# Gated cross-attention, then a top-2 routed mixture of expert feed-forward layers

A Trainium2 kernel in raw Bass, and a series of changes to it. Each change is traced through the code, then its result is given.

The attention part runs over the batches with fast settings and, if a check sets `bad`, again with slow ones; it stores its result to `out` and the normalised tokens to `xn_dram`. The routed part works on `TILES` tiles of 128 slots sorted by expert: GpSimd gathers token rows into the `xg` ring, the tensor engine transposes and multiplies, and the scalar and vector engines form the hidden values. `weigh` on the scalar engine scales each result into a ring of `TR` = 4 `yo` buffers, and GpSimd scatter-adds each buffer into `out`, with `s_yo`, `s_add`, `s_landed` and the `turns` table ordering these steps. `W` holds `EB` = 4 experts; the scalar engine loads the first two, the sync engine the rest, one expert after another, with `s_wr` counting landed pieces. `table` gives each tile the `s_wr` count that its expert needs, and `weights_of` turns that count into the offset in `W`.

## The inputs

The reference program's inputs, by name, type and shape:

~~~text
x: float32 [8, 256, 512]
ctx_2048: float32 [8, 256, 512]
g_xattn: float32 [1]
g_ffn: float32 [1]
L0_xattn_Wq: float32 [256, 256]
L0_xattn_bq: float32 [256]
L0_xattn_Wk: float32 [256, 256]
L0_xattn_bk: float32 [256]
L0_xattn_Wv: float32 [256, 256]
L0_xattn_bv: float32 [256]
L0_xattn_Wo: float32 [256, 256]
L0_xattn_bo: float32 [256]
L0_ffn_gate_w: float32 [12, 512]
L0_ffn_w1: float32 [12, 320, 512]
L0_ffn_w2: float32 [12, 512, 320]
L0_ffn_w3: float32 [12, 320, 512]
~~~

## The kernel

This version passes the check below. Parts that the changes do not touch are left out, as marked.

~~~python
from contextlib import ExitStack
import concourse.bass as bass
from concourse import mybir
ALU = mybir.AluOpType
ACT = mybir.ActivationFunctionType
AX_X = mybir.AxisListType.X
F32 = mybir.dt.float32
F16 = mybir.dt.float16
I32 = mybir.dt.int32
U32 = mybir.dt.uint32
U16 = mybir.dt.uint16
P = 128
EPS = 1e-5
class At:
    def __init__(self, i, mul, add):
        self.i, self.mul, self.add = i, mul, add
    def value(self, k=1, c=0):
        if self.i is None:
            return k * self.add + c
        return self.i * (k * self.mul) + (k * self.add + c)
    def before(self, n):
        return At(self.i, self.mul, self.add - n)
def wait(eng, sem, at, k, c=0, alone=None):
    if at.i is None and k * at.add + c <= 0:
        return
    assert k * at.add + c > 0, "a wait against nothing in a loop's first round"
    value = at.value(k, c)
    if alone is not None and at.i is not None:
        value = eng.to_reg(value)
        eng.wait_ge(alone, 1)
    eng.wait_ge(sem, value)
class Signals:
    def __init__(self, sem):
# ... lines 34 to 66 left out
def flamingo_kernel(nc, x, ctx_in, g_xattn, g_ffn, WqT, bq, WkT, bk, WvT, bv, WoT, bo, gateT, wall, out):
    B, C, T = x.shape
    H, DK = 16, C // 16
    CT, TT = C // P, T // P
    NE = gateT.shape[1]
    WCOL = wall.shape[2]
    FT = 3
    F = (WCOL - FT * T) // (2 * TT)
    assert -(-F // P) == FT
    FL = F - (FT - 1) * P
    TOP = 2
    TOK = B * C
    NT = TOK // P
    TILES = (TOP * TOK + NE * (P - 1)) // P
    SCALE = DK ** -0.5
    ZW = H * T // P
    G = H // 2
    SHIFT = 64.0
    PARTS = 3
    GROUPS, GH = H // 4, 4
    RING = 4
    UM = H * TT // 2
    Z_LEAST, Z_MOST = 1e-20, 1e30
    HOT = TOP * NT // 4
    LO = 2048.0
    TR = 4
    LAG = 2
    DEEP = 3
    PIECES = 4
    EB = 4
    HB = 2 * (FT - 1) + 1
    assert 2 * FL == P
    W2 = TT * 2 * F
    WS, HS = 256.0, 16.0
    WQ = WCOL // 4
    q_dram = nc.dram_tensor("q_parts", [2, C, T], F16).ap()
    k_dram = nc.dram_tensor("k_parts", [2, C, T], F16).ap()
    z_dram = nc.dram_tensor("inverse_sums", [GH, GROUPS, T], F32).ap()
    shift_dram = nc.dram_tensor("shift_rows", [H, T], F16).ap()
    xn_dram = nc.dram_tensor("tokens_normed", [TOK, 2 * T], F16).ap()
    w_dram = nc.dram_tensor("weight_parts", [NE, P, 2, WCOL], F16).ap()
# ... lines 108 to 111 left out
    with top:
        def sb(name, shape, dt=F32, stack=top):
            return stack.enter_context(nc.sbuf_tensor(name, shape, dt))
        def sem(name):
            return top.enter_context(nc.semaphore(name))
# ... lines 117 to 142 left out
        Q = [sb(f"Q{i}", [P, G, T], F16, att) for i in range(2)]
        K = [sb(f"K{i}", [P, G, T], F16, att) for i in range(2)]
        V = [sb(f"V{i}", [P, TT, H, 2 * DK], F32, att) for i in range(2)]
# ... lines 146 to 176 left out
        W = sb("W", [P, EB * 2 * WCOL], F16)
# ... lines 178 to 208 left out
        w_lo = sb("w_lo", [P, TOP * NT], F16)
        slot_tok = sb("slot_tok", [P, TILES], U32)
        slot_out = sb("slot_out", [P, TILES], U32)
        slot_w = sb("slot_w", [P, TILES])
        slot_pad = sb("slot_pad", [P, TILES])
        spare = sb("spare", [P, 2])
        le = sb("le", [P, TILES, NE])
        et_f = sb("et_f", [P, TILES])
        table = sb("table", [P, TILES + NE], U16)
        et_c = sb("et_c", [P, TILES])
        turned = sb("turned", [P, 2, TILES])
        unused = sb("unused", [P, TILES])
        turns = sb("turns", [P, TILES], U16)
        xg = [sb(f"xg{i}", [P, 2 * T], F16) for i in range(TR)]
        xT = [sb(f"xT{i}", [P, 2 * TT, P], F16) for i in range(2)]
        act1 = [sb(f"act1_{i}", [P, F]) for i in range(2)]
        hh = [sb(f"hh{i}", [P, F]) for i in range(2)]
        hs = [sb(f"hs{i}", [P, 2 * F], F16) for i in range(2)]
        hT = [sb(f"hT{i}", [P, HB, P], F16) for i in range(2)]
        yo = [sb(f"yo{i}", [P, T]) for i in range(TR)]
        S = [top.enter_context(nc.psum_tensor(f"S{i}", [P, 2 * T], F32)) for i in range(2)]
        O = [top.enter_context(nc.psum_tensor(f"O{i}", [P, T], F32)) for i in range(2)]
        MA = top.enter_context(nc.psum_tensor("MA", [P, T], F32))
        MC = top.enter_context(nc.psum_tensor("MC", [P, T], F32))
# ... lines 233 to 247 left out
        s_done = sem("s_done")
        def both_runs(eng, attention):
            attention(eng, fast, False)
            eng.wait_ge(s_bad, 1)
            with eng.If(eng.value_load(bad[0:1, 0:1], min_val=0, max_val=1) > 0):
                attention(eng, slow, True)
# ... lines 254 to 268 left out
        A_USES = {n: k for k, n in enumerate(("k0", "k1", "q0", "q1", "v0", "v1"))}
        C_USES = {n: k for k, n in enumerate(("o0", "o1", "t0", "t1", "lg", "lt"))}
        NA, NCU = len(A_USES), len(C_USES)
        EXTRA = {3: "k0", 4: "k1", 5: "q0", 7: "q1", 8: "o0", 9: "v0", 10: "o1", 11: "v1", 12: "t0", 13: "t1",
                 14: "lg", 15: "lt"}
        ON_AT, XN2_AT, SPLIT_AT = 6, 11, 6
        OZ = 16 * 4 * GH
        VS = GROUPS * TT
        def quarters(t):
# ... lines 278 to 288 left out
            return [(v, experts[n // 4], n % 4) for n, v in enumerate(steps)]
        def slots(eng, slot):
            slot(eng, At(None, 0, 0), 0, True, False, False)
            slot(eng, At(None, 0, 1), 1, True, True, False)
            with eng.Fori(0, (B - 2) // 2) as i:
                slot(eng, At(i, 2, 2), 0, True, True, True)
                slot(eng, At(i, 2, 3), 1, True, True, True)
            slot(eng, At(None, 0, B), 0, False, True, True)
            slot(eng, At(None, 0, B + 1), 1, False, False, True)
# ... lines 298 to 318 left out
        s_y = sem("s_y")
        s_yo = sem("s_yo")
        def tiles(eng, step):
            first = TR - 1
            rounds = (TILES - first - 1) // TR
            for n in range(first):
                step(eng, At(None, 0, n), n)
            with eng.Fori(0, rounds) as i:
                for n in range(first, first + TR):
                    step(eng, At(i, TR, n), n)
            for n in range(first + rounds * TR, TILES):
                step(eng, At(None, 0, n), n)
        def load_expert(eng, e):
            flat = w_dram[e].rearrange("p h n -> p (h n)")
            step = 2 * WCOL // PIECES
            for n in range(PIECES):
                at = (e % EB) * 2 * WCOL + n * step
                eng.dma_start(W[:, at:at + step], flat[:, n * step:(n + 1) * step]).then_inc(s_wr, 16)
        s_add = [sem(f"s_add{i}") for i in range(TR)]
        s_turns = sem("s_turns")
        s_landed = sem("s_landed")
        s_stored = sem("s_stored")
        s_spare = sem("s_spare")
        ranks, hots = [0], []
        block = top.enter_context(nc.Block())
        @block.sync
        def _(sp):
            sp.dma_start(w4[:, 0, :, :], WkT.rearrange("(k p) n -> p k n", p=P)).then_inc(s_const, 16)
            def attention(sp, g, guard):
                sp.sem_inc(g.oz, 16)
                sp.sem_inc(g.xnst, 16)
                def load_batch(b, par):
                    sp.dma_start(ctx_sb[par][:, :, :],
                                 c_v[bass.ds(b.value(), 1)].rearrange("b p m t -> p (b m) t")).then_inc(g.xc, 16)
                    sp.dma_start(res[:, bass.ds(b.value(CT * T), CT * T)].rearrange("p (m t) -> p m t", m=CT),
                                 x_v[bass.ds(b.value(), 1)].rearrange("b p m t -> p (b m) t")).then_inc(g.xc, 16)
                def slot(sp, t, par, a, b_, c):
                    if b_ and guard:
# ... lines 357 to 405 left out
                    if c:
                        bc = t.before(2)
                        wait(sp, g.c_free, bc, NCU, C_USES["o1"] + 2, s_bog)
                        sp.dma_start(out_v[bass.ds(bc.value(), 1)].rearrange("b p m t -> p (b m) t"),
                                     res[:, bass.ds(bc.value(CT * T), CT * T)].rearrange("p (m t) -> p m t", m=CT))\
                            .then_inc(g.outst, 16)
                        wait(sp, g.x2l, bc, 1, 1, s_bog)
                        dst = xn_dram[bass.ds(bc.value(C), C)].rearrange("(m p) (h t) -> p h m t", p=P, h=2)
                        sp.dma_start(dst, xs2[:, :, :, :]).then_inc(g.xnst, 16)
                slots(sp, slot)
                sp.wait_ge(g.xnst, 16 * B + 16)
                sp.wait_ge(g.outst, 16 * B)
            both_runs(sp, attention)
            sp.sem_inc(s_stored, 1)
            sp.wait_ge(s_pool_c, 5)
            for n in range(TT):
# ... lines 422 to 424 left out
            for e in range(EB // 2, NE):
                if e == EB:
                    sp.wait_ge(s_table, 2)
                if e >= EB:
                    end = sp.value_load(table[0:1, TILES + e - EB:TILES + e - EB + 1], min_val=1,
                                        max_val=TILES + 1)
                    sp.wait_ge(s_y, end)
                if e == NE - 1:
                    for n in range(2):
                        sp.wait_ge(s_wst[n], 16 * 2 * NE)
                sp.wait_ge(s_wr, 16 * PIECES * e)
                load_expert(sp, e)
            sp.wait_ge(s_wr, 16 * PIECES * NE)
        @block.gpsimd
        def _(pool):
            pool.memset(ident[:, :], 0.0).then_inc(s_pool_c, 1)
            pool.memset(ones[:, :], 1.0).then_inc(s_pool_c, 1)
            pool.memset(neg_half[:, :], -0.5).then_inc(s_pool_c, 1)
            pool.wait_ge(s_pool_c, 3)
            pool.affine_select(out=ident[:, :], in_=ident[:, :], compare_op=ALU.not_equal, fill=1.0, base=0,
                               pattern=[[-1, P]], channel_multiplier=1).then_inc(s_pool_c, 1)
            pool.affine_select(out=below[:, :], in_=ones[:, :], compare_op=ALU.is_gt, fill=0.0, base=0,
                               pattern=[[1, P]], channel_multiplier=-1).then_inc(s_pool_c, 1)
            pool.wait_ge(s_pool_c, 5)
# ... lines 449 to 459 left out
                def lo_part(b, parts, f, hi, lo):
                    wait(pool, hi, b, 1, 1)
                    pool.tensor_tensor(parts[:, 1], f[:, :, :], parts[:, 0], ALU.subtract).then_inc(lo, 1)
# ... lines 463 to 482 left out
                        wait(pool, g.x2h, bc, 1, 1)
                        pool.tensor_tensor(xs2[:, 1], xn2[:, :, :], xs2[:, 0], ALU.subtract).then_inc(g.x2l, 1)
                slots(pool, slot)
            both_runs(pool, attention)
            pool.wait_ge(s_hot, 1)
            for n, values in enumerate((w_hi, w_lo)):
                pool.tensor_tensor(til_w[:, :, n, :], til_tok[:, :, 0, :],
                                   values[:, :].unsqueeze(2).to_broadcast([P, TOP * NT, TILES]), ALU.mult)\
                    .then_inc(s_tilw, 1)
            pool.sem_inc(s_landed, TR)
            pool.wait_ge(s_tok, 1)
            def gather(j):
                if j >= TR:
                    pool.wait_ge(s_xt, j - TR + 1)
                pool.indirect_dma_start(out=xg[j % TR][:, :], out_offset=None, in_=xn_dram[:, :],
                                        in_offset=bass.IndirectOffsetOnAxis(ap=slot_tok[:, j:j + 1], axis=0))\
                    .then_inc(s_xg[j % TR], 16)
            def add(j):
                if j >= DEEP:
                    pool.wait_ge(s_add[(j - DEEP) % TR], 16 * ((j - DEEP) // TR + 1))
                    pool.sem_inc(s_landed, 1)
                if 1 <= j < TR + DEEP - 1:
                    pool.wait_ge(s_yo, j + 1)
                    pool.wait_ge(s_add[(j - 1) % TR], 16 * ((j - 1) // TR + 1))
                elif j >= 1:
                    turn = pool.value_load(turns[0:1, j:j + 1], min_val=0, max_val=3)
                    behind1 = pool.to_reg((turn & 1) * 16 + 16 * ((j - 1) // TR))
                    behind2 = pool.to_reg((turn & 2) * 8 + 16 * ((j - 2) // TR))
                    pool.wait_ge(s_yo, j + 1)
                    pool.wait_ge(s_add[(j - 1) % TR], behind1)
                    pool.wait_ge(s_add[(j - 2) % TR], behind2)
                else:
                    pool.wait_ge(s_yo, 1)
                pool.indirect_dma_start(out=out[:, :],
                                        out_offset=bass.IndirectOffsetOnAxis(ap=slot_out[:, j:j + 1], axis=0),
                                        in_=yo[j % TR][:, :], in_offset=None, compute_op=ALU.add)\
                    .then_inc(s_add[j % TR], 16)
            for j in range(TR):
                gather(j)
            pool.wait_ge(s_tok, 2)
            pool.wait_ge(s_spare, 16 * TT)
            pool.wait_ge(s_stored, 1)
            pool.wait_ge(s_turns, 1)
            for j in range(TILES + LAG):
                if j + TR < TILES:
                    gather(j + TR)
                if j >= LAG:
                    add(j - LAG)
            for n in range(TR):
                pool.wait_ge(s_add[n], 16 * len(range(n, TILES, TR)))
        @block.scalar
        def _(act):
            act.dma_start(bv_r, bv.rearrange("(a n) -> a n", a=1)).then_inc(s_rowc, 16)
            for n, g_ in enumerate((g_xattn, g_ffn)):
                act.dma_start(g_r[:, n:n + 1], g_.rearrange("(a n) -> a n", a=1)).then_inc(s_rowc, 16)
            for dst, src in ((bq_c, bq), (bk_c, bk), (bo_c, bo)):
                act.dma_start(dst, src).then_inc(s_const2, 16)
            for n, src in enumerate((WqT, WvT, WoT)):
                act.dma_start(w4[:, n + 1, :, :], src.rearrange("(k p) n -> p k n", p=P)).then_inc(s_const2, 16)
# ... lines 542 to 544 left out
            def shift_rows(stacks, factor):
                for r0 in (64 * s + 32 for s in range(2)):
                    act.activation(stacks[0][r0:r0 + 32, :, :].rearrange("p g t -> p (g t)"),
                                   ones[r0:r0 + 32, 0:1].to_broadcast([32, G * T]), ACT.Copy, scale=factor)\
                        .then_inc(s_rows[0], 1)
            def load_quarter(e, c):
                act.dma_start(wf[c % 2][:, :], wall[bass.ds(e.value(), 1), :, c * WQ:(c + 1) * WQ]
                              .rearrange("e p n -> p (e n)")).then_inc(s_wf[c % 2], 16)
            def store_quarter(e, c):
                wait(act, s_wlo, e, 4, c + 1, s_bias)
                act.dma_start(w_dram[bass.ds(e.value(), 1), :, :, c * WQ:(c + 1) * WQ]
                              .rearrange("e p h n -> p (e h) n"), wp[c % 2][:, :, :]).then_inc(s_wst[c % 2], 16)
                e, c = (e, c + 2) if c < 2 else (e.before(-1), c - 2)
                if e.i is not None or e.add < NE:
                    load_quarter(e, c)
            def attention(act, g, guard):
# ... lines 561 to 566 left out
                def slot(act, t, par, a, b_, c):
                    splits = [] if guard else quarters(t)
                    if not b_:
                        for _, e, c in splits:
                            store_quarter(e, c)
                        return
                    b = t.before(1)
                    for u in range(2 * VS):
# ... lines 575 to 577 left out
                        for v, e, c in splits:
                            if u == 2 * min(v + 2, VS - 1) + 1:
                                store_quarter(e, c)
                slots(act, slot)
                act.wait_ge(g.pv, B * VS)
                act.wait_ge(g.oz, OZ * B + 16)
            both_runs(act, attention)
            for n in range(2):
                act.wait_ge(s_wst[n], 16 * 2 * (NE - 1))
            for e in range(EB // 2):
                if e >= 1:
                    act.wait_ge(s_wr, 16 * PIECES * e)
                load_expert(act, e)
            act.wait_ge(s_wexp, 1)
            act.activation(el[:, :], dl[:, :], ACT.Exp).then_inc(s_wexp, 1)
            act.activation(warm[:, :], ones[:, 0:1], ACT.Silu)
            def gate_tile(act, j, n):
                wait(act, s_h1, j, 1, 1)
                if n >= 2:
                    wait(act, s_hh, j, 1, -1)
                act.activation(act1[n % 2][:, :], h1_ps, ACT.Silu, scale=1.0 / WS).then_inc(s_silu, 1)
            def hi_part(act, j, n):
                wait(act, s_hh, j, 1, 1)
                if n >= 2:
                    wait(act, s_ht, j, 1, -1)
                act.activation(hs[n % 2][:, 0:F], hh[n % 2][:, :], ACT.Copy).then_inc(s_hi, 1)
            def weigh(act, j, n):
                wait(act, s_y, j, 1, 2)
                wait(act, s_landed, j, 1, 1)
                act.activation(yo[n % TR][:, :], y_ps[:, :], ACT.Copy, scale=slot_w[:, bass.ds(j.value(), 1)])\
                    .then_inc(s_yo, 1)
            def step(act, j, n):
                gate_tile(act, j, n)
                hi_part(act, j, n)
                if n >= 1:
                    weigh(act, j.before(1), n - 1)
                if j.i is None and 1 <= j.add <= 2:
                    store_quarter(At(None, 0, NE - 1), j.add + 1)
            act.wait_ge(s_tok, 3)
            tiles(act, step)
            weigh(act, At(None, 0, TILES - 1), TILES - 1)
        @block.vector
        def _(dve):
            def split_projections(ns):
                for n in ns:
                    dve.tensor_scalar(w4s[:, 0, n], w4[:, n], WS, None, ALU.mult).then_inc(s_w4, 1)
                    dve.wait_ge(s_w4, 2 * n + 1)
                    dve.scalar_tensor_tensor(out=w4s[:, 1, n], in0=w4[:, n], scalar=WS, in1=w4s[:, 0, n],
                                             op0=ALU.mult, op1=ALU.subtract).then_inc(s_w4, 1)
            dve.wait_ge(s_const, 16)
            split_projections((0,))
# ... lines 629 to 632 left out
            def done(ins):
                steps[0] += 1
                ins.then_inc(s_r, 1)
                return steps[0]
            def then(n):
                dve.wait_ge(s_r, n)
            def best(sem_best, n0, n1):
                for n in range(n0, n1):
                    dve.max(top8[:, n, :], logits[:, n * NE:(n + 1) * NE]).then_inc(sem_best, 1)
                dve.wait_ge(sem_best, n1 - n0)
                for n in range(n0, n1):
                    dve.max_index(idx8[:, n, :], top8[:, n, :], logits[:, n * NE:(n + 1) * NE]).then_inc(sem_best, 1)
                dve.wait_ge(sem_best, 2 * (n1 - n0))
            def split_quarter(e, c):
                wait(dve, s_wf[c % 2], e, 16 * 2, 16 * (c // 2 + 1), s_tanh)
                wait(dve, s_wst[c % 2], e, 16 * 2, 16 * (c // 2), s_tanh)
                dve.tensor_scalar(wp[c % 2][:, 0], wf[c % 2][:, :], WS, None, ALU.mult).then_inc(s_whi, 1)
                wait(dve, s_whi, e, 4, c + 1)
                dve.scalar_tensor_tensor(out=wp[c % 2][:, 1], in0=wf[c % 2][:, :], scalar=WS,
                                         in1=wp[c % 2][:, 0], op0=ALU.mult, op1=ALU.subtract).then_inc(s_wlo, 1)
            def attention(dve, g, guard):
                dve.sem_inc(g.c_free, 1)
# ... lines 655 to 658 left out
                def rest(b, m, n=1):
                    return res[:, bass.ds(b.value(CT * T, m * T), n * T)]
                def slot(dve, t, par, a, b_, c):
                    bb, bc = t.before(1), t.before(2)
                    if b_ and guard:
                        wait(dve, g.turned, bb, 1)
                        for u in range(UM):
                            wait(dve, g.raw, bb, UM, u + 1)
                            dve.tensor_reduce(maxima[:, 2 * u:2 * u + 2],
                                              S[u % 2][:, :].rearrange("p (n t) -> p n t", n=2), AX_X, ALU.max)\
                                .then_inc(g.top, 1)
                        wait(dve, g.turned, bb, 1, 1)
                        wait(dve, g.shst, bb, 16)
                        dve.tensor_scalar(shift_t[:, :], O[0][0:H * TT, 0:P], -1.0 / SHIFT, None, ALU.mult)\
# ... lines 673 to 681 left out
                    if c:
                        wait(dve, g.zl, bc, 16, 16)
                        if not guard:
                            for n, (bound, op) in enumerate(((Z_LEAST, ALU.is_ge), (Z_MOST, ALU.is_le))):
                                wait(dve, g.ok, bc, 2, 1 + n)
                                dve.scalar_tensor_tensor(out=ok[:, :], in0=zl[:, :], scalar=bound,
                                                         in1=ok[:, :], op0=op, op1=ALU.mult).then_inc(g.ok, 1)
                        dve.reciprocal(zr[:, :], zl[:, :]).then_inc(g.rz, 1)
                        if not (a or b_) and not guard:
                            dve.wait_ge(g.ok, 2 * B + 1)
                            dve.tensor_reduce(ok_min[:, :], ok[:, :], AX_X, ALU.min).then_inc(s_okall, 1)
                            dve.wait_ge(s_oksum, 1)
                            dve.tensor_scalar(bad[:, :], MC[:, 0:1], P - 0.5, None, ALU.is_lt).then_inc(s_bad, 1)
# ... lines 695 to 706 left out
                    for v in range(VS):
# ... lines 708 to 712 left out
                        if t.i is None and t.add == 0 and not guard and v == SPLIT_AT:
                            split_projections((2, 3))
                            dve.wait_ge(s_tanh, 1)
                            dve.tensor_scalar(bog_c, bo_c, tg_c[:, 0:1], None, ALU.mult).then_inc(s_bog, 1)
                            dve.tensor_scalar(tgs_c, tg_c[:, 0:1], 1.0 / WS, None, ALU.mult).then_inc(s_bog, 1)
                            dve.wait_ge(s_bog, 2)
                        if t.i is None and t.add == 0 and not guard and v == 2:
                            dve.wait_ge(s_const2, 16 * NCONST2)
                            split_projections((1,))
                        if a and v == 2:
                            wait(dve, g.rstd, t, 1, 1)
                            wait(dve, g.xl, t, 1)
                            for m in range(CT):
                                dve.tensor_scalar(xn[:, m, :], rest(t, m), mv[:, m, 0:1], rstd[:, m:m + 1],
                                                  ALU.subtract, ALU.mult).then_inc(g.xn, 1)
                            wait(dve, g.xn, t, CT, CT)
                            dve.tensor_copy(xs[:, 0], xn[:, :, :]).then_inc(g.xh, 1)
                        if c and v == ON_AT:
                            wait(dve, g.oz, bc, OZ, OZ + 16)
                            wait(dve, g.ol, bc, 1, 1)
                            if a:
                                wait(dve, g.kl, t, 1, 1)
                            dve.tensor_tensor(on[:, :, :], oc[:, :, :], zc[:, :, :], ALU.mult).then_inc(g.on, 1)
                            wait(dve, g.on, bc, 1, 2)
                            dve.tensor_copy(os_[:, 0], on[:, :, :]).then_inc(g.oh, 1)
# ... lines 738 to 762 left out
                        if c and what in C_USES:
                            wait(dve, g.c_full, bc, NCU, C_USES[what] + 1)
                            if what[0] == "o":
                                m = int(what[1])
                                wait(dve, g.xb, bc, CT, m + 1)
                                dve.scalar_tensor_tensor(out=rest(bc, m), in0=MC[:, :], scalar=tgs_c,
                                                         in1=rest(bc, m), op0=ALU.mult, op1=ALU.add).then_inc(g.c_free, 1)
                            elif what[0] == "t":
                                dve.tensor_copy(xT2[:, int(what[1]), :], MC[:, :]).then_inc(g.c_free, 1)
# ... lines 772 to 783 left out
                        if c and v == XN2_AT:
                            wait(dve, g.rstd2, bc, 1, 1)
                            wait(dve, g.xnst, bc, 16, 16)
                            for m in range(CT):
                                dve.tensor_scalar(xn2[:, m, :], rest(bc, m), mv2[:, m, 0:1], rstd2[:, m:m + 1],
                                                  ALU.subtract, ALU.mult).then_inc(g.xn2, 1)
                            wait(dve, g.xn2, bc, CT, CT)
                            dve.tensor_copy(xs2[:, 0], xn2[:, :, :]).then_inc(g.x2h, 1)
# ... lines 792 to 874 left out
            PAIRS = TOP * NT
            last = done(dve.tensor_tensor(til_tok[:, :, 0, :], iota_f[:, 0:TILES].unsqueeze(1).to_broadcast([P, PAIRS, TILES]),
                                          til_f[:, :].unsqueeze(2).to_broadcast([P, PAIRS, TILES]), ALU.is_equal))
            then(last)
            dve.sem_inc(s_hot, 1)
            last = done(dve.tensor_tensor(til_tok[:, :, 1, :], til_tok[:, :, 0, :],
                                          tok_f[:, :].unsqueeze(2).to_broadcast([P, PAIRS, TILES]), ALU.mult))
            for n in range(0, PAIRS, HOT):
                hots.append(done(dve.tensor_tensor(
# ... lines 884 to 887 left out
            dve.tensor_copy(slot_tok[:, :], tab[:, 1]).then_inc(s_tok, 1)
            last = done(dve.tensor_scalar(slot_pad[:, :], tab[:, 0], spare[:, 0:1], spare[:, 1:2], ALU.mult, ALU.add))
            then(last)
            dve.tensor_tensor(slot_out[:, :], tab[:, 1], slot_pad[:, :], ALU.add).then_inc(s_tok, 1)
            last = done(dve.tensor_tensor(le[:, :, :], endt[:, :].unsqueeze(1).to_broadcast([P, TILES, NE]),
                                          iota_f[:, 0:TILES].unsqueeze(2).to_broadcast([P, TILES, NE]), ALU.is_le))
            then(last)
            last = done(dve.tensor_reduce(et_f[:, :], le[:, :, :], AX_X, ALU.add))
            then(last)
            last = done(dve.tensor_scalar(et_c[:, :], et_f[:, :], float(NE - 1), None, ALU.min))
            then(last)
            dve.tensor_scalar(table[:, TILES:TILES + NE], endt[:, :], 1.0, None, ALU.add).then_inc(s_table, 1)
            dve.tensor_scalar(table[:, 0:TILES], et_c[:, :], 1.0, 16.0 * PIECES, ALU.add, ALU.mult).then_inc(s_table, 1)
            dve.wait_ge(s_tab, 2)
            last = done(dve.tensor_scalar(slot_w[:, :], MA[:, TILES:2 * TILES], 1.0 / (LO * WS * HS), None, ALU.mult))
            then(last)
            dve.scalar_tensor_tensor(out=slot_w[:, :], in0=MA[:, 0:TILES], scalar=1.0 / (WS * HS), in1=slot_w[:, :],
                                     op0=ALU.mult, op1=ALU.add).then_inc(s_tok, 1)
            last = done(dve.tensor_scalar(unused[:, :], et_f[:, :], NE - 0.5, None, ALU.is_gt))
            for n in range(2):
                last = done(dve.tensor_tensor(turned[:, n, 2:TILES], et_f[:, 2:TILES], et_f[:, 1 - n:TILES - 1 - n],
                                              ALU.is_gt))
            then(last)
            for n in range(2):
                last = done(dve.tensor_tensor(turned[:, n, 2:TILES], turned[:, n, 2:TILES], unused[:, 2:TILES], ALU.max))
            then(last)
            dve.scalar_tensor_tensor(out=turns[:, 2:TILES], in0=turned[:, 1, 2:TILES], scalar=2.0,
                                     in1=turned[:, 0, 2:TILES], op0=ALU.mult, op1=ALU.add).then_inc(s_turns, 1)
            def x_out(dve, j, n):
                wait(dve, s_xt, j, 1, 1)
                if n >= 2:
                    wait(dve, s_h, j, 1, -1)
                dve.tensor_copy(xT[n % 2][:, :, :], xt_ps.rearrange("p (k n) -> p k n", n=P)).then_inc(s_xT, 1)
            def step(dve, j, n):
                par = n % 2
                wait(dve, s_silu, j, 1, 1)
                if n >= 1:
                    wait(dve, s_ht, j, 1, -1)
                wait(dve, s_h, j, 1, 1)
                dve.scalar_tensor_tensor(out=hh[par][:, :], in0=h3_ps, scalar=HS / WS, in1=act1[par][:, :],
                                         op0=ALU.mult, op1=ALU.mult).then_inc(s_hh, 1)
                if n < TILES - 1:
                    x_out(dve, At(j.i, j.mul, j.add + 1), n + 1)
                wait(dve, s_hi, j, 1, 1)
                dve.tensor_tensor(hs[par][:, F:F + FL], hh[par][:, F - FL:F], hs[par][:, F - FL:F], ALU.subtract)
                dve.tensor_tensor(hs[par][:, F + FL:2 * F], hh[par][:, 0:F - FL], hs[par][:, 0:F - FL], ALU.subtract)\
                    .then_inc(s_lo, 1)
                wait(dve, s_ht, j, 1, 1)
                if n >= 2:
                    wait(dve, s_y, j, 1)
                dve.tensor_copy(hT[par][:, :, :], ht_ps[:, 0:HB * P].rearrange("p (k n) -> p k n", n=P))\
                    .then_inc(s_hT, 1)
                if j.i is None and j.add < 2:
                    split_quarter(At(None, 0, NE - 1), j.add + 2)
# ... lines 942 to 944 left out
        def _(pe):
# ... lines 946 to 950 left out
            def attention(pe, g, guard):
# ... lines 952 to 964 left out
                def row_maxima(b, par):
# ... lines 966 to 978 left out
                    wait(pe, g.os, b, GROUPS, 0, s_bias)
                    pe.transpose(O[0][0:H * TT, 0:P], maxima[:, :], ident[:, :]).then_inc(g.turned, 1)
                    wait(pe, g.shld, b, 32, 32)
                def values(b, par, v):
# ... lines 983 to 995 left out
                PASSES = ((0, 0), (1, 0), (0, 1))
# ... lines 997 to 1013 left out
                def three(bank, w, m, src, b, hi, lo, first, c):
                    for n, (wp_, xp) in enumerate(PASSES):
                        if first and n == 0:
                            if w == 3 and b.i is not None:
                                pe.wait_ge(s_w4, 8)
                            wait(pe, hi, b, 1, 1)
                        if first and xp == 1:
                            wait(pe, lo, b, 1, c)
                        for k in range(CT):
                            last = pe.matmul(bank[:, :], w4s[:, wp_, w, k, m * P:(m + 1) * P], src[:, xp, k, :],
                                             start=(n == 0 and k == 0), stop=(n == len(PASSES) - 1 and k == CT - 1))
                    return last
                def output(b, what):
                    wait(pe, g.c_free, b, NCU, C_USES[what] + 1, s_bias if what == "lt" else None)
                    if what[0] == "o":
                        m = int(what[1])
# ... lines 1030 to 1087 left out
            last.then_inc(s_tab, 1)
            pe.wait_ge(s_table, 2)
            pe.sem_inc(s_y, 1)
            def turn_x(j, n):
                pe.wait_ge(s_xg[n % TR], At(j.i, j.mul // TR, j.add // TR).value(16, 16))
                wait(pe, s_xT, j, 1)
                for k in range(2 * TT):
                    last = pe.transpose(xt_ps[:, k * P:(k + 1) * P], xg[n % TR][:, k * P:(k + 1) * P], ident16[:, :])
                last.then_inc(s_xt, 1)
            def weights_of(j):
                one = 16 * PIECES
                landed = pe.value_load(table[0:1, bass.ds(j.value(), 1)], min_val=one, max_val=one * NE)
                return landed, ((landed - one) & (one * (EB - 1))) * (2 * WCOL // one)
            def hidden(j, par, off):
                for n, (ps, full) in enumerate(((h1_ps, s_h1), (h3_ps, s_h))):
                    for k in range(TT):
                        for xp, w in ((0, 0), (0, 1), (1, 0)):
                            last = pe.matmul(ps, xT[par][:, xp * TT + k, :],
                                             W[:, bass.ds(off + (w * WCOL + (2 * k + n) * F), F)],
                                             start=(k == 0 and (xp, w) == (0, 0)),
                                             stop=(k == TT - 1 and (xp, w) == (1, 0)))
                    last.then_inc(full, 1)
            def turn_h(j, par):
                wait(pe, s_lo, j, 1, 1)
                wait(pe, s_hT, j, 1)
                for k in range(HB):
                    c = (F + FL if k % 2 else 0) + k // 2 * P if k < HB - 1 else F - FL
                    last = pe.transpose(ht_ps[:, k * P:(k + 1) * P], hs[par][:, c:c + P], ident16[:, :])
                last.then_inc(s_ht, 1)
            def down(j, par, off):
                wait(pe, s_hT, j, 1, 1)
                wait(pe, s_yo, j, 1)
                products = [(2 * k + hp, P, k, w) for k in range(FT - 1) for hp, w in ((0, 0), (0, 1), (1, 0))]
                products += [(HB - 1, FL, FT - 1, 1), (HB - 1, P, FT - 1, 0)]
                for n, (block, rows_, k, w) in enumerate(products):
                    last = pe.matmul(y_ps[:, :], hT[par][0:rows_, block, :],
                                     W[0:rows_, bass.ds(off + (w * WCOL + W2 + k * T), T)],
                                     start=(n == 0), stop=(n == len(products) - 1))
                last.then_inc(s_y, 1)
            def step(pe, j, n):
                if n >= 1:
                    _, off_before = weights_of(j.before(1))
                landed, off = weights_of(j)
                pe.wait_ge(s_wr, landed)
                wait(pe, s_xT, j, 1, 1)
                if n >= 1:
                    turn_h(j.before(1), (n - 1) % 2)
                hidden(j, n % 2, off)
                if n < TILES - 1:
                    turn_x(At(j.i, j.mul, j.add + 1), n + 1)
                if n >= 1:
                    down(j.before(1), (n - 1) % 2, off_before)
# ... lines 1140 to 1143 left out
def kernel(**inputs):
# ... lines 1145 to 1149 left out
    NE, F, T = w1.shape
    FT = -(-F // P)
# ... lines 1152 to 1168 left out
    args = [nc.dram_tensor(k, v.shape, mybir.dt.from_np(v.dtype), kind="ExternalInput").ap()
            for k, v in arrays.items()]
    B, C, T = a["x"].shape
    out = nc.dram_tensor("out", [B * C + P, T], F32, kind="ExternalOutput").ap()
# ... lines 1173 to 1176 left out
~~~

## The check

Each version is built for the chip and then run in the instruction-level simulator with its race detector on. The run must end, and the outputs must be finite and agree with the reference within bounds. A version can fail by a data race (a PSUM bank conflict among them), a semaphore race, a deadlock, NaN or inf, wrong values, a read of memory that it has not written, or a refusal by the build. The simulator fills memory that was never written with NaN and refuses most reads of bytes that still belong to an earlier tile.

## Change 1, to the kernel above

~~~diff
--- before.py
+++ after.py
@@ -91,7 +91,6 @@
     LO = 2048.0
     TR = 4
     LAG = 2
-    DEEP = 3
     PIECES = 4
     EB = 4
     HB = 2 * (FT - 1) + 1
@@ -215,10 +214,6 @@
         le = sb("le", [P, TILES, NE])
         et_f = sb("et_f", [P, TILES])
         table = sb("table", [P, TILES + NE], U16)
-        et_c = sb("et_c", [P, TILES])
-        turned = sb("turned", [P, 2, TILES])
-        unused = sb("unused", [P, TILES])
-        turns = sb("turns", [P, TILES], U16)
         xg = [sb(f"xg{i}", [P, 2 * T], F16) for i in range(TR)]
         xT = [sb(f"xT{i}", [P, 2 * TT, P], F16) for i in range(2)]
         act1 = [sb(f"act1_{i}", [P, F]) for i in range(2)]
@@ -334,9 +329,9 @@
             for n in range(PIECES):
                 at = (e % EB) * 2 * WCOL + n * step
                 eng.dma_start(W[:, at:at + step], flat[:, n * step:(n + 1) * step]).then_inc(s_wr, 16)
-        s_add = [sem(f"s_add{i}") for i in range(TR)]
-        s_turns = sem("s_turns")
+        s_add = sem("s_add")
         s_landed = sem("s_landed")
+        s_addb = [sem(f"s_addb{i}") for i in range(TR)]
         s_stored = sem("s_stored")
         s_spare = sem("s_spare")
         ranks, hots = [0], []
@@ -498,38 +493,26 @@
                                         in_offset=bass.IndirectOffsetOnAxis(ap=slot_tok[:, j:j + 1], axis=0))\
                     .then_inc(s_xg[j % TR], 16)
             def add(j):
-                if j >= DEEP:
-                    pool.wait_ge(s_add[(j - DEEP) % TR], 16 * ((j - DEEP) // TR + 1))
+                pool.wait_ge(s_yo, j + 1)
+                if j >= 3:
+                    pool.wait_ge(s_addb[(j - 3) % TR], 16 * ((j - 3) // TR + 1))
                     pool.sem_inc(s_landed, 1)
-                if 1 <= j < TR + DEEP - 1:
-                    pool.wait_ge(s_yo, j + 1)
-                    pool.wait_ge(s_add[(j - 1) % TR], 16 * ((j - 1) // TR + 1))
-                elif j >= 1:
-                    turn = pool.value_load(turns[0:1, j:j + 1], min_val=0, max_val=3)
-                    behind1 = pool.to_reg((turn & 1) * 16 + 16 * ((j - 1) // TR))
-                    behind2 = pool.to_reg((turn & 2) * 8 + 16 * ((j - 2) // TR))
-                    pool.wait_ge(s_yo, j + 1)
-                    pool.wait_ge(s_add[(j - 1) % TR], behind1)
-                    pool.wait_ge(s_add[(j - 2) % TR], behind2)
-                else:
-                    pool.wait_ge(s_yo, 1)
                 pool.indirect_dma_start(out=out[:, :],
                                         out_offset=bass.IndirectOffsetOnAxis(ap=slot_out[:, j:j + 1], axis=0),
                                         in_=yo[j % TR][:, :], in_offset=None, compute_op=ALU.add)\
-                    .then_inc(s_add[j % TR], 16)
+                    .then_inc(s_addb[j % TR], 16)
             for j in range(TR):
                 gather(j)
             pool.wait_ge(s_tok, 2)
             pool.wait_ge(s_spare, 16 * TT)
             pool.wait_ge(s_stored, 1)
-            pool.wait_ge(s_turns, 1)
             for j in range(TILES + LAG):
                 if j + TR < TILES:
                     gather(j + TR)
                 if j >= LAG:
                     add(j - LAG)
             for n in range(TR):
-                pool.wait_ge(s_add[n], 16 * len(range(n, TILES, TR)))
+                pool.wait_ge(s_addb[n], 16 * len(range(n, TILES, TR)))
         @block.scalar
         def _(act):
             act.dma_start(bv_r, bv.rearrange("(a n) -> a n", a=1)).then_inc(s_rowc, 16)
@@ -894,25 +877,15 @@
             then(last)
             last = done(dve.tensor_reduce(et_f[:, :], le[:, :, :], AX_X, ALU.add))
             then(last)
-            last = done(dve.tensor_scalar(et_c[:, :], et_f[:, :], float(NE - 1), None, ALU.min))
+            last = done(dve.tensor_scalar(et_f[:, :], et_f[:, :], float(NE - 1), None, ALU.min))
             then(last)
             dve.tensor_scalar(table[:, TILES:TILES + NE], endt[:, :], 1.0, None, ALU.add).then_inc(s_table, 1)
-            dve.tensor_scalar(table[:, 0:TILES], et_c[:, :], 1.0, 16.0 * PIECES, ALU.add, ALU.mult).then_inc(s_table, 1)
+            dve.tensor_scalar(table[:, 0:TILES], et_f[:, :], 1.0, 16.0 * PIECES, ALU.add, ALU.mult).then_inc(s_table, 1)
             dve.wait_ge(s_tab, 2)
             last = done(dve.tensor_scalar(slot_w[:, :], MA[:, TILES:2 * TILES], 1.0 / (LO * WS * HS), None, ALU.mult))
             then(last)
             dve.scalar_tensor_tensor(out=slot_w[:, :], in0=MA[:, 0:TILES], scalar=1.0 / (WS * HS), in1=slot_w[:, :],
                                      op0=ALU.mult, op1=ALU.add).then_inc(s_tok, 1)
-            last = done(dve.tensor_scalar(unused[:, :], et_f[:, :], NE - 0.5, None, ALU.is_gt))
-            for n in range(2):
-                last = done(dve.tensor_tensor(turned[:, n, 2:TILES], et_f[:, 2:TILES], et_f[:, 1 - n:TILES - 1 - n],
-                                              ALU.is_gt))
-            then(last)
-            for n in range(2):
-                last = done(dve.tensor_tensor(turned[:, n, 2:TILES], turned[:, n, 2:TILES], unused[:, 2:TILES], ALU.max))
-            then(last)
-            dve.scalar_tensor_tensor(out=turns[:, 2:TILES], in0=turned[:, 1, 2:TILES], scalar=2.0,
-                                     in1=turned[:, 0, 2:TILES], op0=ALU.mult, op1=ALU.add).then_inc(s_turns, 1)
             def x_out(dve, j, n):
                 wait(dve, s_xt, j, 1, 1)
                 if n >= 2:
~~~

The change drops the `turns` ordering and lets each scatter-add into `out` wait only for the add three tiles earlier, counted on the `s_addb` ring. Two things are to be checked: whether accumulating DMAs that can be in flight together never touch the same rows of `out`, and whether `s_landed` lets `weigh` rewrite a `yo` buffer only after the add that reads it has landed.

Each `add(j)` accumulates into `out`: it reads its rows and writes them later. Its only wait on other adds, `pool.wait_ge(s_addb[(j - 3) % TR], 16 * ((j - 3) // TR + 1))`, names add `j - 3`, so adds `j - 1` and `j - 2` may be in flight beside it. The Trainium skill's DMA page says that a write landing between an accumulate's read and its write is lost, and that one queue orders nothing across the 16 engines.

With `TOP = 2` a token owns two slots, in tiles of two different experts. Tiles of one expert share no token, but where `et_f` rises nothing keeps a token's two slots more than two tiles apart. The removed code made each of adds 1 to 5 wait for the add before it, and from add 6 on its `turns` bits made an add wait for add `j - 2`, or for both predecessors, at these tiles and at unused ones. Now one add's read of `out` is unordered against another's write of the same row.

After `add(j)` raises it, `s_landed` is `j + 2`. `weigh` of tile `j` needs `j + 1`, raised by add `j - 1` once add `j - 4`, the reader of `yo[j % TR]`, has landed. That place holds; the race is on `out`.

Verdict: it fails with a data race.

Result: the version failed with a data race.

~~~text
RaceCondition: Single-core race (core 0)
READ(out) without proper synchronization with prior op WRITE(out) that updates s_addb1 to 16, but this READ only waited on s_addb1 >= 0. Both are SDMA packets (numbered per (queue, engine) ring, over the whole run, in the order their producers registered them): prior is packet #9 on SWDGE queue 0 (qPoolDynamic) engine 0; current is packet #13 on SWDGE queue 0 (qPoolDynamic) engine 15: different SDMA engines of one queue, and nothing but a waited semaphore orders packets across engines. Remedy: wait the earlier DMA's semaphore before issuing the later one, or keep every packet of one destinatio [cut]
[cut]
~~~

## Change 2, to the kernel above

~~~diff
--- before.py
+++ after.py
@@ -91,7 +91,6 @@
     LO = 2048.0
     TR = 4
     LAG = 2
-    DEEP = 3
     PIECES = 4
     EB = 4
     HB = 2 * (FT - 1) + 1
@@ -215,10 +214,6 @@
         le = sb("le", [P, TILES, NE])
         et_f = sb("et_f", [P, TILES])
         table = sb("table", [P, TILES + NE], U16)
-        et_c = sb("et_c", [P, TILES])
-        turned = sb("turned", [P, 2, TILES])
-        unused = sb("unused", [P, TILES])
-        turns = sb("turns", [P, TILES], U16)
         xg = [sb(f"xg{i}", [P, 2 * T], F16) for i in range(TR)]
         xT = [sb(f"xT{i}", [P, 2 * TT, P], F16) for i in range(2)]
         act1 = [sb(f"act1_{i}", [P, F]) for i in range(2)]
@@ -334,8 +329,7 @@
             for n in range(PIECES):
                 at = (e % EB) * 2 * WCOL + n * step
                 eng.dma_start(W[:, at:at + step], flat[:, n * step:(n + 1) * step]).then_inc(s_wr, 16)
-        s_add = [sem(f"s_add{i}") for i in range(TR)]
-        s_turns = sem("s_turns")
+        s_add = sem("s_add")
         s_landed = sem("s_landed")
         s_stored = sem("s_stored")
         s_spare = sem("s_spare")
@@ -498,38 +492,25 @@
                                         in_offset=bass.IndirectOffsetOnAxis(ap=slot_tok[:, j:j + 1], axis=0))\
                     .then_inc(s_xg[j % TR], 16)
             def add(j):
-                if j >= DEEP:
-                    pool.wait_ge(s_add[(j - DEEP) % TR], 16 * ((j - DEEP) // TR + 1))
+                pool.wait_ge(s_yo, j + 1)
+                if j >= 1:
+                    pool.wait_ge(s_add, 16 * j)
                     pool.sem_inc(s_landed, 1)
-                if 1 <= j < TR + DEEP - 1:
-                    pool.wait_ge(s_yo, j + 1)
-                    pool.wait_ge(s_add[(j - 1) % TR], 16 * ((j - 1) // TR + 1))
-                elif j >= 1:
-                    turn = pool.value_load(turns[0:1, j:j + 1], min_val=0, max_val=3)
-                    behind1 = pool.to_reg((turn & 1) * 16 + 16 * ((j - 1) // TR))
-                    behind2 = pool.to_reg((turn & 2) * 8 + 16 * ((j - 2) // TR))
-                    pool.wait_ge(s_yo, j + 1)
-                    pool.wait_ge(s_add[(j - 1) % TR], behind1)
-                    pool.wait_ge(s_add[(j - 2) % TR], behind2)
-                else:
-                    pool.wait_ge(s_yo, 1)
                 pool.indirect_dma_start(out=out[:, :],
                                         out_offset=bass.IndirectOffsetOnAxis(ap=slot_out[:, j:j + 1], axis=0),
                                         in_=yo[j % TR][:, :], in_offset=None, compute_op=ALU.add)\
-                    .then_inc(s_add[j % TR], 16)
+                    .then_inc(s_add, 16)
             for j in range(TR):
                 gather(j)
             pool.wait_ge(s_tok, 2)
             pool.wait_ge(s_spare, 16 * TT)
             pool.wait_ge(s_stored, 1)
-            pool.wait_ge(s_turns, 1)
             for j in range(TILES + LAG):
                 if j + TR < TILES:
                     gather(j + TR)
                 if j >= LAG:
                     add(j - LAG)
-            for n in range(TR):
-                pool.wait_ge(s_add[n], 16 * len(range(n, TILES, TR)))
+            pool.wait_ge(s_add, 16 * TILES)
         @block.scalar
         def _(act):
             act.dma_start(bv_r, bv.rearrange("(a n) -> a n", a=1)).then_inc(s_rowc, 16)
@@ -894,25 +875,15 @@
             then(last)
             last = done(dve.tensor_reduce(et_f[:, :], le[:, :, :], AX_X, ALU.add))
             then(last)
-            last = done(dve.tensor_scalar(et_c[:, :], et_f[:, :], float(NE - 1), None, ALU.min))
+            last = done(dve.tensor_scalar(et_f[:, :], et_f[:, :], float(NE - 1), None, ALU.min))
             then(last)
             dve.tensor_scalar(table[:, TILES:TILES + NE], endt[:, :], 1.0, None, ALU.add).then_inc(s_table, 1)
-            dve.tensor_scalar(table[:, 0:TILES], et_c[:, :], 1.0, 16.0 * PIECES, ALU.add, ALU.mult).then_inc(s_table, 1)
+            dve.tensor_scalar(table[:, 0:TILES], et_f[:, :], 1.0, 16.0 * PIECES, ALU.add, ALU.mult).then_inc(s_table, 1)
             dve.wait_ge(s_tab, 2)
             last = done(dve.tensor_scalar(slot_w[:, :], MA[:, TILES:2 * TILES], 1.0 / (LO * WS * HS), None, ALU.mult))
             then(last)
             dve.scalar_tensor_tensor(out=slot_w[:, :], in0=MA[:, 0:TILES], scalar=1.0 / (WS * HS), in1=slot_w[:, :],
                                      op0=ALU.mult, op1=ALU.add).then_inc(s_tok, 1)
-            last = done(dve.tensor_scalar(unused[:, :], et_f[:, :], NE - 0.5, None, ALU.is_gt))
-            for n in range(2):
-                last = done(dve.tensor_tensor(turned[:, n, 2:TILES], et_f[:, 2:TILES], et_f[:, 1 - n:TILES - 1 - n],
-                                              ALU.is_gt))
-            then(last)
-            for n in range(2):
-                last = done(dve.tensor_tensor(turned[:, n, 2:TILES], turned[:, n, 2:TILES], unused[:, 2:TILES], ALU.max))
-            then(last)
-            dve.scalar_tensor_tensor(out=turns[:, 2:TILES], in0=turned[:, 1, 2:TILES], scalar=2.0,
-                                     in1=turned[:, 0, 2:TILES], op0=ALU.mult, op1=ALU.add).then_inc(s_turns, 1)
             def x_out(dve, j, n):
                 wait(dve, s_xt, j, 1, 1)
                 if n >= 2:
~~~

The change replaces the `s_add` ring and the `turns` table by one `s_add`, and each scatter-add waits for all earlier ones. Two things are to be checked: whether `s_landed`, now raised from the second add on, reaches `weigh`'s count only once the add reading that `yo` buffer has landed, and whether the `gather`, `add` and `weigh` waits always let one another proceed.

`s_landed` starts at `TR` = 4, and each `add(j)` with `j >= 1` raises it by 1 behind `pool.wait_ge(s_add, 16 * j)`. At that wait only adds 0 to `j - 1` have been issued, 16 each, so the count is full only when all of them have landed. `weigh` of tile `j` waits for `j + 1`. From tile 4 on this takes the increment in add `j - 3`, behind which adds 0 to `j - 4` have landed, and add `j - 4` is the last reader of `yo[j % TR]`. Adds never overlap, so `out` needs no `turns`.

The first four calls of `weigh` are served by the initial 4. Later, add `j - 3` stands in GpSimd's iteration `j - 1`, behind `gather(j + 3)`. That gather waits for `s_xt` of `j`, raised by the `turn_x` of tile `j - 1`, which the tensor engine issues in step `j - 2`, ahead of that step's `down`. The add itself needs `s_yo` of `j - 2`, from `weigh` of tile `j - 3`, and earlier adds. Every condition belongs to an earlier tile, so no waits close a circle.

Verdict: it passes the check.

Result: the version passed the check.

## Change 3, on top of change 2

~~~diff
--- before.py
+++ after.py
@@ -90,8 +90,6 @@
     HOT = TOP * NT // 4
     LO = 2048.0
     TR = 4
-    LAG = 2
-    PIECES = 4
     EB = 4
     HB = 2 * (FT - 1) + 1
     assert 2 * FL == P
@@ -323,14 +321,7 @@
                     step(eng, At(i, TR, n), n)
             for n in range(first + rounds * TR, TILES):
                 step(eng, At(None, 0, n), n)
-        def load_expert(eng, e):
-            flat = w_dram[e].rearrange("p h n -> p (h n)")
-            step = 2 * WCOL // PIECES
-            for n in range(PIECES):
-                at = (e % EB) * 2 * WCOL + n * step
-                eng.dma_start(W[:, at:at + step], flat[:, n * step:(n + 1) * step]).then_inc(s_wr, 16)
         s_add = sem("s_add")
-        s_landed = sem("s_landed")
         s_stored = sem("s_stored")
         s_spare = sem("s_spare")
         ranks, hots = [0], []
@@ -426,9 +417,10 @@
                 if e == NE - 1:
                     for n in range(2):
                         sp.wait_ge(s_wst[n], 16 * 2 * NE)
-                sp.wait_ge(s_wr, 16 * PIECES * e)
-                load_expert(sp, e)
-            sp.wait_ge(s_wr, 16 * PIECES * NE)
+                sp.wait_ge(s_wr, 16 * e)
+                sp.dma_start(W[:, (e % EB) * 2 * WCOL:(e % EB + 1) * 2 * WCOL],
+                             w_dram[e].rearrange("p h n -> p (h n)")).then_inc(s_wr, 16)
+            sp.wait_ge(s_wr, 16 * NE)
         @block.gpsimd
         def _(pool):
             pool.memset(ident[:, :], 0.0).then_inc(s_pool_c, 1)
@@ -483,7 +475,6 @@
                 pool.tensor_tensor(til_w[:, :, n, :], til_tok[:, :, 0, :],
                                    values[:, :].unsqueeze(2).to_broadcast([P, TOP * NT, TILES]), ALU.mult)\
                     .then_inc(s_tilw, 1)
-            pool.sem_inc(s_landed, TR)
             pool.wait_ge(s_tok, 1)
             def gather(j):
                 if j >= TR:
@@ -491,25 +482,21 @@
                 pool.indirect_dma_start(out=xg[j % TR][:, :], out_offset=None, in_=xn_dram[:, :],
                                         in_offset=bass.IndirectOffsetOnAxis(ap=slot_tok[:, j:j + 1], axis=0))\
                     .then_inc(s_xg[j % TR], 16)
-            def add(j):
-                pool.wait_ge(s_yo, j + 1)
-                if j >= 1:
-                    pool.wait_ge(s_add, 16 * j)
-                    pool.sem_inc(s_landed, 1)
-                pool.indirect_dma_start(out=out[:, :],
-                                        out_offset=bass.IndirectOffsetOnAxis(ap=slot_out[:, j:j + 1], axis=0),
-                                        in_=yo[j % TR][:, :], in_offset=None, compute_op=ALU.add)\
-                    .then_inc(s_add, 16)
             for j in range(TR):
                 gather(j)
             pool.wait_ge(s_tok, 2)
             pool.wait_ge(s_spare, 16 * TT)
             pool.wait_ge(s_stored, 1)
-            for j in range(TILES + LAG):
+            for j in range(TILES):
+                pool.wait_ge(s_yo, j + 1)
+                if j >= 1:
+                    pool.wait_ge(s_add, 16 * j)
+                pool.indirect_dma_start(out=out[:, :],
+                                        out_offset=bass.IndirectOffsetOnAxis(ap=slot_out[:, j:j + 1], axis=0),
+                                        in_=yo[j % TR][:, :], in_offset=None, compute_op=ALU.add)\
+                    .then_inc(s_add, 16)
                 if j + TR < TILES:
                     gather(j + TR)
-                if j >= LAG:
-                    add(j - LAG)
             pool.wait_ge(s_add, 16 * TILES)
         @block.scalar
         def _(act):
@@ -567,8 +554,9 @@
                 act.wait_ge(s_wst[n], 16 * 2 * (NE - 1))
             for e in range(EB // 2):
                 if e >= 1:
-                    act.wait_ge(s_wr, 16 * PIECES * e)
-                load_expert(act, e)
+                    act.wait_ge(s_wr, 16 * e)
+                act.dma_start(W[:, e * 2 * WCOL:(e + 1) * 2 * WCOL], w_dram[e].rearrange("p h n -> p (h n)"))\
+                    .then_inc(s_wr, 16)
             act.wait_ge(s_wexp, 1)
             act.activation(el[:, :], dl[:, :], ACT.Exp).then_inc(s_wexp, 1)
             act.activation(warm[:, :], ones[:, 0:1], ACT.Silu)
@@ -584,7 +572,8 @@
                 act.activation(hs[n % 2][:, 0:F], hh[n % 2][:, :], ACT.Copy).then_inc(s_hi, 1)
             def weigh(act, j, n):
                 wait(act, s_y, j, 1, 2)
-                wait(act, s_landed, j, 1, 1)
+                if n >= TR:
+                    wait(act, s_add, j, 16, 16 - 16 * TR)
                 act.activation(yo[n % TR][:, :], y_ps[:, :], ACT.Copy, scale=slot_w[:, bass.ds(j.value(), 1)])\
                     .then_inc(s_yo, 1)
             def step(act, j, n):
@@ -878,7 +867,7 @@
             last = done(dve.tensor_scalar(et_f[:, :], et_f[:, :], float(NE - 1), None, ALU.min))
             then(last)
             dve.tensor_scalar(table[:, TILES:TILES + NE], endt[:, :], 1.0, None, ALU.add).then_inc(s_table, 1)
-            dve.tensor_scalar(table[:, 0:TILES], et_f[:, :], 1.0, 16.0 * PIECES, ALU.add, ALU.mult).then_inc(s_table, 1)
+            dve.tensor_scalar(table[:, 0:TILES], et_f[:, :], 1.0, 16.0, ALU.add, ALU.mult).then_inc(s_table, 1)
             dve.wait_ge(s_tab, 2)
             last = done(dve.tensor_scalar(slot_w[:, :], MA[:, TILES:2 * TILES], 1.0 / (LO * WS * HS), None, ALU.mult))
             then(last)
@@ -1066,9 +1055,8 @@
                     last = pe.transpose(xt_ps[:, k * P:(k + 1) * P], xg[n % TR][:, k * P:(k + 1) * P], ident16[:, :])
                 last.then_inc(s_xt, 1)
             def weights_of(j):
-                one = 16 * PIECES
-                landed = pe.value_load(table[0:1, bass.ds(j.value(), 1)], min_val=one, max_val=one * NE)
-                return landed, ((landed - one) & (one * (EB - 1))) * (2 * WCOL // one)
+                landed = pe.value_load(table[0:1, bass.ds(j.value(), 1)], min_val=16, max_val=16 * NE)
+                return landed, ((landed - 16) & (16 * (EB - 1))) * (2 * WCOL // 16)
             def hidden(j, par, off):
                 for n, (ps, full) in enumerate(((h1_ps, s_h1), (h3_ps, s_h))):
                     for k in range(TT):
~~~

The change loads each expert with one DMA, issues each scatter-add before the next `gather`, and replaces `s_landed` by a wait on `s_add` in `weigh`. Two things are to be checked: whether every rewrite of a `yo` buffer follows its earlier add, also where `n >= TR` is false inside the `Fori`, and whether the `s_wr` counts agree with `table` and `weights_of`.

With `n >= TR`, `weigh` of tile `j` waits for `s_add` of 16 * (`j` - 3). Adds run one at a time, so this means adds 0 to `j - 4` have landed, the last being the reader of `yo[n % TR]`. Inside the `Fori`, `weigh` receives `n` from 2 to 5, so two of its four bodies skip this wait in every round. They still wait for `s_y` of `j + 2`, set by `down` of tile `j`. The tensor engine issues that in step `j + 1`, after `turn_x` of tile `j + 2`, which waits for gather `j + 2`. GpSimd issues that gather in iteration `j - 2`, past its wait for 16 * (`j` - 2), so add `j - 4` has landed. GpSimd's wait for `s_yo` of `j + 1` needs only gathers up to `j + 2`, already issued.

Every load adds 16 and waits for 16 * `e` first, so one load is in flight and 16 * (`e` + 1) means loads 0 to `e` are in `W`. `table` holds 16 per expert plus 16. `weights_of` subtracts 16, masks with 48 and multiplies by `2 * WCOL // 16`, giving `(e % EB) * 2 * WCOL`, the offset the loads use.

Verdict: it passes the check.

Result: the version passed the check.

## Change 4, on top of change 2

~~~diff
--- before.py
+++ after.py
@@ -426,9 +426,10 @@
                 if e == NE - 1:
                     for n in range(2):
                         sp.wait_ge(s_wst[n], 16 * 2 * NE)
-                sp.wait_ge(s_wr, 16 * PIECES * e)
-                load_expert(sp, e)
-            sp.wait_ge(s_wr, 16 * PIECES * NE)
+                sp.wait_ge(s_wr, 16 * e)
+                sp.dma_start(W[:, (e % EB) * 2 * WCOL:(e % EB + 1) * 2 * WCOL],
+                             w_dram[e].rearrange("p h n -> p (h n)")).then_inc(s_wr, 16)
+            sp.wait_ge(s_wr, 16 * NE)
         @block.gpsimd
         def _(pool):
             pool.memset(ident[:, :], 0.0).then_inc(s_pool_c, 1)
~~~

The change makes the sync engine load each of its experts with one DMA and count `s_wr` in steps of 16 per expert. Two things are to be checked: whether `s_wr` reaches every count that `table` hands to the tensor engine's wait, and whether the sync engine's wait for `16 * e` means that all earlier expert loads into `W` have landed.

The scalar engine still calls `load_expert` for experts 0 and 1: four DMAs of 16, 64 per expert. The sync engine's loads from `EB // 2` = 2 on now add 16 each, so `s_wr` ends at 128 + 16 * (`NE` - 2). `table` still holds `16.0 * PIECES`, 64, per expert, up to 64 * `NE`. For any `NE` above 2 that exceeds the total, so a tile of the last expert would wait for ever.

A fault before the tiles comes first. At `e` = 2 the sync engine executes `sp.wait_ge(s_wr, 16 * e)`, a wait for 32, while the scalar engine has four pieces of expert 0 in flight, worth 64, with 64 more to follow. By the Trainium skill's DMA page each DMA engine posts its share when its own data lands, so 32 can be made up from different pieces. The wait does not say which bytes of `W` have landed, let alone that both experts have. The sync engine's own 16 then mixes in, and the tensor engine's 64 for expert 0 can be met with a piece missing. This is a semaphore race on `s_wr`.

Verdict: it fails with a semaphore race.

Result: the version failed with a semaphore race.

~~~text
SemaphoreRace: SP (I-741) waits for semaphore $224 s_wr >= 32, which can be met by Activation (I-2939) (incremented it to 16), Activation (I-2940) (incremented it to 32) and also by Activation (I-2939) (incremented it to 16), Activation (I-2940) (incremented it to 32), Activation (I-2941) (incremented it to 48), Activation (I-2942) (incremented it to 64), Activation (I-2947) (incremented it to 128): on hardware the wait may pass after either.
~~~
